# A change to a kernel

A Trainium2 kernel in raw Bass. Each change is traced through the code before it is run; then its result is given, and at the end why.

## The inputs

From the reference program:

~~~python
kernel_name = 'mk_flamingo_gated_d4_seqx_r4_61c94e'
~~~

The reference program's inputs, by name, type and shape:

~~~text
x: float32 [2, 1024, 256]
ctx_1024: float32 [2, 154, 256]
mask_BxS2_bk0: bool [2, 154]
g_xattn: float32 [4]
g_ffn: float32 [4]
L0_xattn_w_q: float32 [256, 256]
L0_xattn_w_k: float32 [256, 256]
L0_xattn_w_v: float32 [256, 256]
L0_ffn_Wr: float32 [256, 8]
L0_ffn_W1: float32 [8, 256, 1024]
L0_ffn_b1: float32 [8, 1024]
L0_ffn_W2: float32 [8, 1024, 256]
L0_ffn_b2: float32 [8, 256]
L1_xattn_ln_x_g: float32 [256]
L1_xattn_ln_x_b: float32 [256]
L1_xattn_ln_l_g: float32 [256]
L1_xattn_ln_l_b: float32 [256]
L1_xattn_q_gamma: float32 [64]
L1_xattn_k_gamma: float32 [64]
L1_xattn_W_q: float32 [256, 256]
L1_xattn_W_kv: float32 [256, 512]
L1_xattn_W_out: float32 [256, 256]
L1_xattn_b_out: float32 [256]
L1_ffn_W1: float32 [8, 256, 512]
L1_ffn_b1: float32 [8, 512]
L1_ffn_W3: float32 [8, 256, 512]
L1_ffn_b3: float32 [8, 512]
L1_ffn_W2: float32 [8, 512, 256]
L1_ffn_b2: float32 [8, 256]
L1_ffn_Wg: float32 [256, 8]
L1_ffn_bg: float32 [8]
L1_ffn_Wf: float32 [256, 256]
L1_ffn_bf: float32 [256]
L2_xattn_w_sim: float32 [768]
L2_xattn_b_sim: float32 [1]
L2_xattn_W_qv: float32 [1024, 256]
L2_xattn_b_qv: float32 [256]
L2_ffn_gate_w: float32 [8, 256]
L2_ffn_gate_b: float32 [8]
L2_ffn_rms_w: float32 [8]
L2_ffn_w1: float32 [8, 256, 512]
L2_ffn_b1: float32 [8, 512]
L2_ffn_w2: float32 [8, 512, 256]
L2_ffn_b2: float32 [8, 256]
L3_xattn_ln_g: float32 [256]
L3_xattn_ln_b: float32 [256]
L3_xattn_Wq: float32 [256, 1024]
L3_xattn_Wkv: float32 [256, 2048]
L3_xattn_Wm: float32 [256, 1024]
L3_xattn_Wo: float32 [1024, 256]
L3_xattn_bo: float32 [256]
L3_ffn_wg: float32 [32, 256]
L3_ffn_w1: float32 [32, 256, 256]
L3_ffn_w2: float32 [32, 256, 256]
L3_ffn_w3: float32 [32, 256, 256]
L3_ffn_sw1: float32 [256, 256]
L3_ffn_sw2: float32 [256, 256]
L3_ffn_sw3: float32 [256, 256]
~~~

## The kernel

This version passes the check below. Parts that the changes do not touch are left out, as marked.

~~~python
import collections
import itertools
from contextlib import ExitStack, contextmanager
import concourse.bass as bass
from concourse import mybir
F32 = mybir.dt.float32
F32R = mybir.dt.float32r
I32 = mybir.dt.int32
U32 = mybir.dt.uint32
ALU = mybir.AluOpType
ACT = mybir.ActivationFunctionType
AX = mybir.AxisListType
P = 128
BATCH, SEQ, D = 2, 1024, 256
TOKENS = BATCH * SEQ
TILES = TOKENS // P
BATCH_TILES = SEQ // P
DC = D // P
CTX = 154
CTX_FIRST = 78
CHUNKS = ((0, CTX_FIRST), (CTX_FIRST, CTX - CTX_FIRST))
EPS = 1e-5
TURN_BANKS = 4
class Steps:
    def __init__(self, engine, sem, first=0):
        self.engine, self.sem, self.first, self.n = engine, sem, first, 0
# ... lines 27 to 38 left out
ROOT_STEPS = 12
# ... lines 40 to 49 left out
def row_statistics(dve, chip, sem, first, source, twice=False, made=False):
    if not made:
        with dve.Fori(0, TILES // 4) as i:
            for u in range(4):
                dve.bn_stats(tile_of(chip.stats, i * 4 + u), tile_of(source, i * 4 + u)).then_inc(sem, 1)
        first += TILES
        dve.wait_ge(sem, first)
    aggregate(dve, sem, first, chip.stats[:], chip.mean[:], chip.inv_std[:],
              (chip.small_a[:], chip.small_b[:], chip.small_c[:]), twice)
# ... lines 59 to 65 stand in the diff
    dve.tensor_tensor(b, m2_even, m2_odd, ALU.add).then_inc(sem, 1)
    dve.wait_ge(sem, first + 3)
    step = Steps(dve, sem, first + 3)
    step(dve.tensor_scalar(mean, mean, 0.5, None, ALU.mult))
    step(dve.tensor_tensor(a, a, a, ALU.mult))
    step(dve.scalar_tensor_tensor(a, a, D / 4.0, b, ALU.mult, ALU.add))
    scale, eps = ((1.0 + EPS) / D, EPS * EPS) if twice else (1.0 / D, EPS)
    inverse_root(dve, step, inv_std, a, scale, eps, (b, c))
def normalize_dve(dve, chip, s, source):
# ... lines 75 to 90 stand in the diff
            act.copy(chip.xt[:, :, tokens],
                     psum[:, t % TURN_BANKS, 0:D].rearrange("p (c t) -> p c t", c=DC)).then_inc(s.turned_read, 1)
        else:
            for c in range(DC):
# ... lines 95 to 100 stand in the diff
def scope(nc, stack, stage, clear=True):
    def sb(name, shape, dtype=F32):
        return stack.enter_context(nc.sbuf_tensor(f"{stage}_{name}", shape, dtype))
    def psum(name, shape, dtype=F32):
        return stack.enter_context(nc.psum_tensor(f"{stage}_{name}", shape, dtype))
    semaphores = []
    def sem(name):
        semaphores.append(nc.alloc_semaphore(name=f"{stage}_{name}"))
        return semaphores[-1]
# ... lines 110 to 112 left out
        nc.all_engine_barrier()
# ... lines 114 to 137 stand in the diff
    with ExitStack() as stack:
        sb, psum, sem = scope(nc, stack, "setup")
        turned = psum("turned", [P, 4, 512])
        loaded, made, ident_made, ctx_turned, ctx_kept, tanh_done = (
            sem(n) for n in ("loaded", "made", "ident_made", "ctx_turned", "ctx_kept", "tanh_done"))
# ... lines 143 to 182 left out
def l0_attention(nc, chip, I):
    with ExitStack() as stack:
        sb, psum, sem = scope(nc, stack, "l0a")
        wq, wk, wv = (sb(n, [P, DC, D]) for n in ("wq", "wk", "wv"))
        wvt, wqk_t = sb("wvt", [P, DC, D]), sb("wqk_t", [P, DC, D])
        keys = sb("keys", [P, DC, BATCH * CTX])
        values = sb("values", [P, BATCH, 2, D])
        xt = sb("xt", [P, 2, BATCH, DC, P])
# ... lines 191 to 193 left out
        pa = psum("pa", [P, 2, 512])
        pb = psum("pb", [P, 2, 512])
        pc = psum("pc", [P, 2, 512])
        pd = psum("pd", [P, 2, 512])
        w_loaded, wv_turned, wv_kept, wqk_done, wqk_kept, keys_done, keys_kept = (sem(n) for n in (
            "w_loaded", "wv_turned", "wv_kept", "wqk_done", "wqk_kept", "keys_done", "keys_kept"))
        values_done, values_kept, norm_steps, staged, turned, xt_kept = (sem(n) for n in (
            "values_done", "values_kept", "norm_steps", "staged", "turned", "xt_kept"))
        scored, maxed, exped, probs_turned, probs_kept, out_done, factored, added = (sem(n) for n in (
# ... lines 203 to 214 stand in the diff
            for o in range(DC):
# ... lines 216 to 236 left out
            def turn(i):
# ... lines 238 to 244 left out
                ins.then_inc(turned, 1)
            def score(i):
                pe.wait_ge(xt_kept, i + 1)
                if i >= 2:
                    pe.wait_ge(exped, 2 * i - 2)
                for u in range(BATCH):
                    for c in range(DC):
                        ins = pe.matmul(pb[:, i % 2, u * CTX:(u + 1) * CTX], xt[:, i % 2, u, c, :], keys[:, c, u * CTX:(u + 1) * CTX],
                                        start=c == 0, stop=c == DC - 1)
                ins.then_inc(scored, 1)
# ... lines 255 to 277 left out
            for i in range(STEPS):
# ... lines 279 to 281 left out
                if i + 2 < STEPS:
# ... lines 283 to 288 stand in the diff
            act.wait_ge(wqk_done, 1)
            act.copy(wqk_t[:], pb[:, :, 0:D]).then_inc(wqk_kept, 1)
            act.wait_ge(keys_done, 1)
            act.mul(keys[:], pc[:, :, 0:BATCH * CTX], D ** -0.5).then_inc(keys_kept, 1)
            def keep(i):
                act.wait_ge(turned, i + 1)
# ... lines 295 to 314 left out
        def _(dve):
# ... lines 316 to 318 left out
            def normalize(i):
                for u in range(BATCH):
                    t = i + u * STEPS
                    dve.tensor_scalar(chip.xn[:, t, :], chip.x[:, t, :], chip.mean[:, t:t + 1], chip.inv_std[:, t:t + 1],
                                      ALU.subtract, ALU.mult).then_inc(staged, 1)
            def find_max(i):
                dve.wait_ge(scored, i + 1)
                if i >= 2:
                    dve.wait_ge(exped, 2 * i - 2)
                dve.tensor_reduce(neg_max[:, i % 2, :], pb[:, i % 2, 0:BATCH * CTX].rearrange("p (u k) -> p u k", u=BATCH),
                                  AX.X, ALU.max, negate=True).then_inc(maxed, 1)
            def make_factor(i):
                dve.wait_ge(exped, 2 * i + 2)
# ... lines 332 to 361 left out
            for i in range(STEPS):
# ... lines 363 to 366 left out
                if i + 3 < STEPS:
# ... lines 368 to 373 stand in the diff
def choose(dve, step, scores, onehot, order, value, best, drop):
    n = scores.shape[2]
# ... lines 376 to 418 left out
        yield engine.snap(g, min_val=1, max_val=max_tiles)
# ... lines 420 to 428 left out
    pool.iota(columns, [[1, columns.shape[1]]], base=0, channel_multiplier=0).then_inc(sem, 1)
# ... lines 430 to 445 left out
        ins = pe.matmul(out, at_lane[:, n, :], values[:, n, :], start=n == 0, stop=n == entries - 1)
# ... lines 447 to 485 left out
    rows = nc.dram_tensor("l0f_rows", [TOKENS + P, D], F32, kind="Internal").ap()
    sums = nc.dram_tensor("l0f_sums", [TOKENS + P, D], F32, kind="Internal").ap()
    with ExitStack() as stack:
        sb, psum, sem = scope(nc, stack, "l0f")
# ... lines 490 to 498 left out
        tiles, ends = sb("tiles", [P, E]), sb("ends", [P, E])
        tile_counts, later_tiles = sb("tile_counts", [P, E], I32), sb("later_tiles", [P, 1], I32)
        slot, lane, column_of = (sb(n, [P, TILES], I32) for n in ("slot", "lane", "column_of"))
        lanes, columns, ids, own = sb("lanes", [P, P], I32), sb("columns", [P, SLOT_TILES], I32), sb("ids", [P, TILES]), sb("own", [P, 1])
# ... lines 503 to 513 left out
        turn = TurnSemaphores(sem, "t")
# ... lines 515 to 521 left out
        w_loaded = [sem("w_loaded0"), sem("w_loaded1")]
# ... lines 523 to 710 left out
    rows = nc.dram_tensor("l1f_rows", [TOKENS + P, D], F32, kind="Internal").ap()
    outs = nc.dram_tensor("l1f_outs", [K * TOKENS + P, D], F32, kind="Internal").ap()
    with ExitStack() as stack:
        sb, psum, sem = scope(nc, stack, "l1f")
# ... lines 715 to 726 left out
        tiles, ends = sb("tiles", [P, E]), sb("ends", [P, E])
        tile_counts, later_tiles = sb("tile_counts", [P, E], I32), sb("later_tiles", [P, 1], I32)
        slot, lane, column_of = (sb(n, [P, ENTRIES], I32) for n in ("slot", "lane", "column_of"))
        lanes, columns, ids, own = sb("lanes", [P, P], I32), sb("columns", [P, SLOT_TILES], I32), sb("ids", [P, ENTRIES]), sb("own", [P, 1])
# ... lines 731 to 744 left out
        turn = TurnSemaphores(sem, "t")
# ... lines 746 to 753 left out
        w_loaded = [sem("w_loaded0"), sem("w_loaded1")]
# ... lines 755 to 1013 left out
def l2_attention(nc, chip, I):
    with ExitStack() as stack:
# ... lines 1016 to 1022 stand in the diff
        hq_t, xhq_t = sb("hq_t", [P, DC, TOKENS]), sb("xhq_t", [P, DC, TOKENS])
# ... lines 1024 to 1038 stand in the diff
            return tensor[:].rearrange("p (u i) d -> p u i d", u=BATCH)[:, :, i, :]
        def columns_of(tensor, i):
            return tensor[:].rearrange("p c (u i t) -> p u c i t", u=BATCH, t=P)[:, :, :, i, :]
        def in_bank(bank):
# ... lines 1043 to 1057 stand in the diff
            def turn(i):
                pe.wait_ge(staged, 2 * i + 2)
                if i >= 2:
                    pe.wait_ge(xt_kept, i - 1)
# ... lines 1062 to 1097 left out
            def multiply_out(i):
                if i == 0:
                    pe.wait_ge(w_loaded, 16)
                pe.wait_ge(hq_kept, i + 1)
                pe.wait_ge(xhq_kept, i + 1)
                if i >= 2:
                    pe.wait_ge(added, i - 1)
                for u in range(BATCH):
                    tokens = slice((i + u * STEPS) * P, (i + u * STEPS + 1) * P)
                    out = po[:, i % 2, u * D:(u + 1) * D]
                    for c in range(DC):
                        pe.matmul(out, hq_t[:, c, tokens], w[:, 1, c, :], start=c == 0, stop=False)
                    for c in range(DC):
                        ins = pe.matmul(out, xhq_t[:, c, tokens], w[:, 2, c, :], start=False, stop=c == DC - 1)
                ins.then_inc(out_done, 1)
# ... lines 1113 to 1116 left out
            for i in range(STEPS):
# ... lines 1118 to 1129 left out
                if i == STEPS - 1:
                    pe.wait_ge(min_steps, 2)
                    pe.matmul(pb[:, 0, 0:BATCH], chip.ones[0:1, :], batch_min[:], start=True, stop=True).then_inc(shift_done, 1)
# ... lines 1133 to 1146 stand in the diff
                for u in range(BATCH):
                    tokens = slice((i + u * STEPS) * P, (i + u * STEPS + 1) * P)
# ... lines 1149 to 1182 left out
        def _(pool):
            pool.wait_ge(gb_made, 1)
            for i in range(STEPS):
# ... lines 1186 to 1188 left out
                pool.wait_ge(xt_kept, i + 1)
                pool.wait_ge(hq_kept, i + 1)
                for u in range(BATCH):
                    tokens = slice((i + u * STEPS) * P, (i + u * STEPS + 1) * P)
                    ins = pool.tensor_tensor(xhq_t[:, :, tokens], hq_t[:, :, tokens], chip.xt[:, :, tokens], ALU.mult)
# ... lines 1194 to 1200 stand in the diff
                    dve.tensor_scalar(chip.xn[:, t, :], chip.x[:, t, :], chip.mean[:, t:t + 1], chip.inv_std[:, t:t + 1],
                                      ALU.subtract, ALU.mult).then_inc(staged, 1)
            def find_max(i):
                dve.wait_ge(scored, i + 1)
# ... lines 1205 to 1207 left out
            def scale(i):
# ... lines 1209 to 1226 left out
            def pair_moments(n):
                dve.wait_ge(added, n + 1)
# ... lines 1229 to 1244 stand in the diff
            for i in range(STEPS):
                if i + 1 < STEPS:
                    find_max(i + 1)
                else:
                    dve.wait_ge(maxed, STEPS)
# ... lines 1250 to 1254 left out
                else:
# ... lines 1256 to 1258 left out
                    step(dve.tensor_copy(shift[:], pb[:, 0, 0:BATCH]))
                if i >= 1:
# ... lines 1261 to 1266 stand in the diff
            step(dve.tensor_tensor(hc[:], pa[:, 1, BATCH:BATCH + BATCH * DC].rearrange("p (b c) -> p b c", b=BATCH), spread(inv_sums[:], DC), ALU.mult))
            dve.wait_ge(w_loaded, 16)
# ... lines 1269 to 1277 left out
def l2_ffn(nc, chip, I):
# ... lines 1279 to 1281 left out
    BLOCKS = TOKENS // BLOCK
    with ExitStack() as stack:
        sb, psum, sem = scope(nc, stack, "l2f")
# ... lines 1285 to 1296 left out
        turn = TurnSemaphores(sem, "t")
        (loaded, gate_turned, gate_kept, norm_steps, routed, squared, exped, route_steps, h_done, h_kept, pair_kept, y_done, y_kept, added) = (
            sem(n) for n in ("loaded", "gate_turned", "gate_kept", "norm_steps", "routed", "squared", "exped", "route_steps",
                             "h_done", "h_kept", "pair_kept", "y_done", "y_kept", "added"))
        w_hi_made, w_lo_made, x_hi_made, x_lo_made, lo_made, passed = (sem(n) for n in ("w_hi_made", "w_lo_made", "x_hi_made", "x_lo_made", "lo_made", "passed"))
        logits_made = sem("logits_made")
        w_loaded = [sem("w_loaded0"), sem("w_loaded1")]
# ... lines 1304 to 1334 left out
        def _(pe):
# ... lines 1336 to 1349 left out
            def run(i, more):
                first = more
# ... lines 1352 to 1367 left out
                def multiply_out(n):
                    u, b = n // BLOCKS, n % BLOCKS
                    at = i * (2 * BLOCKS) + n
                    pe.wait_ge(lo_made, at * FC + FC + FC)
                    for bank in range(2):
                        pe.wait_ge(y_kept, at * 2 + (bank + 1))
                        for half in range(2):
                            j = 2 * bank + half
                            for f in range(FC):
                                for part, (h, a) in enumerate(((hidden_hi, w_hi), (hidden_hi, w_lo), (hidden_lo, w_hi))):
                                    ins = pe.matmul(p_y[:, bank, half * D:(half + 1) * D], h[:, n % 2, f, j * P:(j + 1) * P],
                                                    a[:, u, 1, f * D:(f + 1) * D], start=f == 0 and part == 0,
                                                    stop=f == FC - 1 and part == 2)
                        ins.then_inc(y_done, 1)
# ... lines 1382 to 1493 left out
HEAD = 64
# ... lines 1495 to 1501 left out
Q_PARTS = ("q0", "q1", "k0", "k1", "kc")
V_PARTS = ("v0", "v1", "v2", "v3", "v4")
# ... lines 1504 to 1508 left out
    row, rows = CHUNKS[c - BATCH_TILES]
# ... lines 1510 to 1526 left out
        self.names, self.done, self.read, self.shift, self.maxima = names, done, read, shift, maxima
# ... lines 1528 to 1542 left out
        self.pairs_kept, self.side, self.last_t0 = pairs_kept, side, last_t0
# ... lines 1544 to 1551 left out
    side=dict(t1=7, nB=10, o0=12, o1=16, o2=24, t0=29, o3=32, nA=33, e0=37, e1=38),
# ... lines 1553 to 1558 left out
    side=dict(q0=1, q1=3, k0=4, k1=5, kc=6, v0=8, t1=9, o0=10, nB=11, v1=14, v2=17, o1=18, v3=25, v4=27, t0=29, nA=31, o2=34, o3=37, e0=38, e1=39),
# ... lines 1560 to 1564 left out
    def __init__(self, nc, sb, psum, sem, projected, gate, plan, out_t=None):
# ... lines 1566 to 1568 left out
        self.prepares = 8
# ... lines 1570 to 1575 left out
        self.pt = sb("pt", [P, self.pt_slots, BLOCK])
# ... lines 1577 to 1584 left out
        self.banks = banks = psum("banks", [P, 6, 512])
        self.s_bank, self.st_bank, self.o_bank = banks[:, 0:3, :], banks[:, 3:5, :], banks[:, 5, :]
        self.first_banks = (banks[:, 0:3, :], banks[:, 3:6, :])
        self.side = psum("side", [P, 2, 512])
        self.side_read = [sem("side_read0"), sem("side_read1")]
        self.prepared, self.side_done, self.hi_kept = sem("prepared"), sem("side_done"), sem("hi_kept")
        self.q_doubled, self.k_doubled = sem("q_doubled"), sem("k_doubled")
        self.scored, self.maxed, self.st_done, self.exped = sem("scored"), sem("maxed"), sem("st_done"), sem("exped")
# ... lines 1593 to 1597 left out
        self.parts = Q_PARTS + V_PARTS if projected else ()
        self.first_order = list(self.parts + ("nA",))
        self.order = self.by_slot(("nB", "t1", *self.parts, *FIRST_OUT, "t0", "nA", *LAST_OUT))
        self.prologue = Uses(self.first_order, 0, 0, 0, 0)
# ... lines 1602 to 1624 left out
        self.row, self.ones, self.columns = row, ones, columns
def attention_prepare(pool, chip, a):
    ones = lambda ap: pool.memset(ap.bitcast(F32), 1.0).then_inc(a.prepared, 1)
# ... lines 1628 to 1643 left out
        ins = pe.matmul(bank[h * HEAD:(h + 1) * HEAD, :], chip.ones[:, 0:HEAD], a.sums[:, b, h, :], start=True, stop=True)
# ... lines 1645 to 1647 left out
        ins = pe.matmul(bank[:, i * D:(i + 1) * D], a.out_t[:, parity, (t + i) * P:(t + i + 1) * P], w_out, start=True, stop=True)
    return ins
def side_pe(pe, chip, a, uses, name, unit, u, project):
    bank = a.side[:, uses.bank(name), :]
    if not (isinstance(unit, int) and uses is a.prologue and uses.read_before(name) == 0):
        pe.wait_ge(a.side_read[uses.bank(name)], uses.read_before(name))
    if name[0] == "n":
        b = "AB".index(name[1])
        pe.wait_ge(a.maxed, uses.maxima + (8 if b == 0 else 0))
        ins = pe.transpose(bank[0:8, 0:P], a.maxima[:, b * 8:b * 8 + 8], chip.ident[:])
    elif name in ("t0", "t1", "tr"):
        pe.wait_ge(a.summed, number(unit, {"t0": 0, "t1": -1, "tr": 1}[name]) * SUMS_OF_BLOCK + a.pairs_kept)
        ins = totals_pe(pe, chip, a, bank, 0 if name == "t0" else 1)
    elif name[0] == "o":
        j = int(name[1])
        if j == 0:
            pe.wait_ge(a.ot_done, number(unit, -2) + 3)
            project.w_out_ready(pe, unit, u)
        if j == 2:
            pe.wait_ge(a.ot_done, number(unit, -1) + 3)
        ins = out_pe(pe, a, bank, 1 - u, 2 * j, project.w_out(unit))
    elif name[0] == "e":
        j = int(name[1])
        if j == 0:
            pe.wait_ge(a.ot_done, number(unit, 0) + 3)
        if j == 2:
            pe.wait_ge(a.last_scaled, 1)
        project.w_out_ready(pe, unit + 1, 1 - u)
        ins = out_pe(pe, a, bank, u, 2 * j, project.w_out(unit + 1))
    else:
        ins = project.pe(pe, bank, name, unit, u)
    ins.then_inc(a.side_done, 1)
def scores_pe(pe, a, unit, u, m, mask, uses, project):
    h, t = maxima_tile(m)
    banks = a.s_bank if unit is not None else a.first_banks[m % 2]
    if m == 0:
        project.keys_ready(pe, 0 if unit is None else unit, uses)
        pe.wait_ge(a.q_doubled, 64 if unit is None else unit * 64 + 64)
    if unit is not None:
        pe.wait_ge(a.maxed, unit * 16 + m)
    elif m >= 2:
        pe.wait_ge(a.maxed, m - 1)
    lhs = a.q1[:, u, h, t * P:(t + 1) * P]
    for c in range(3):
        at, end = c * BLOCK, min((c + 1) * BLOCK, KEYS)
        masked = mask is not None and c == 2
        ins = pe.matmul(banks[:, c, 0:end - at], lhs, a.k1[:, u, h, at:end], start=True, stop=not masked)
        if masked:
            ins = pe.matmul(banks[:, c, 0:end - at], mask.ones[:], mask.row[:, u * CTX:(u + 1) * CTX], start=False, stop=True)
    ins.then_inc(a.scored, 1)
# ... lines 1698 to 1704 left out
    at = dict(a.plan.side)
# ... lines 1706 to 1708 left out
def attention_pe(pe, chip, a, unit, u, uses, project, mask=None, following=True):
    slots = side_slots(a, following)
    pe.wait_ge(a.k_doubled, unit * 96 + 96)
    for bank in range(2):
# ... lines 1713 to 1728 left out
        row, rows = key_chunk(c)
# ... lines 1730 to 1759 left out
def attention_act(act, a, unit, u, uses, scale, project, mask=None, following=True):
# ... lines 1761 to 1763 left out
        row, rows = key_chunk(c)
# ... lines 1765 to 1771 left out
        bias = mask.columns[0:rows, u * 2 + c - 8:u * 2 + c - 7] if mask is not None and c >= 8 else 0.0
# ... lines 1773 to 1799 left out
    bank = a.side[:, uses.bank(name), :]
# ... lines 1801 to 1811 left out
    to, columns = (a.q1 if name[0] == "q" else a.k1), part_columns(name)
# ... lines 1813 to 1816 left out
    bank = a.side[:, uses.bank(name), :]
# ... lines 1818 to 1827 left out
    columns = part_columns(name)
# ... lines 1829 to 1833 left out
        ins = dve.tensor_tensor(out, bank[hi, 0:columns.stop - columns.start], source[hi, u, h, columns].bitcast(F32), ALU.subtract)
    ins.then_inc(a.side_read[uses.bank(name)], 1)
def add_output(dve, chip, a, uses, name, u, last=False):
# ... lines 1837 to 1845 left out
    banks = a.s_bank if unit is not None else a.first_banks[m % 2]
# ... lines 1847 to 1852 left out
def attention_dve(dve, chip, a, unit, u, uses, project, following=True):
# ... lines 1854 to 1883 left out
    rows, slot = key_chunk(c)[1], a.pt_slot(u, 2 * pair)
# ... lines 1885 to 1912 left out
def attention_sync(sp, a, unit, u, following=True, extra=None):
# ... lines 1914 to 1942 left out
        columns = part_columns(name)
# ... lines 1944 to 1949 left out
def first_maxima_pe(pe, chip, a, project, mask=None):
    for name in a.parts:
        side_pe(pe, chip, a, a.prologue, name, 0, 0, project)
    for m in range(8):
        scores_pe(pe, a, None, 0, m, mask, a.prologue, project)
    side_pe(pe, chip, a, a.prologue, "nA", 0, 0, project)
    pe.wait_ge(a.prepared, a.prepares)
# ... lines 1957 to 1979 left out
def l1_attention(nc, chip, I):
    PAIRS = 2
    INNER = 2 * HEAD * PAIRS
# ... lines 1983 to 1986 left out
    with ExitStack() as kept_stack:
        sb, _, sem = scope(nc, kept_stack, "l1a")
# ... lines 1989 to 1994 left out
        q_t = chip.xt
        wo_loaded = sem("wo_loaded")
# ... lines 1997 to 2003 stand in the diff
            qk = sb("qk", [P, TILES + CT, 2 * INNER])
# ... lines 2005 to 2007 left out
            banks, pt, pc = psum("banks", [P, 4, 512]), psum("pt", [P, 2, 512]), psum("pc", [P, 2, 512])
# ... lines 2009 to 2019 stand in the diff
                return P if t < TILES else CHUNKS[t % 2][1]
            HALF = BATCH_TILES + 2
            GROUP = HALF // 2
# ... lines 2023 to 2040 stand in the diff
                j = n // 2 + 2
                return j if n % 2 == 0 and j < X_PAIRS else None
            @block.gpsimd
            def _(pool):
                pool.memset(c_stats[:], 0.0).then_inc(made, 1)
                pool.memset(sums[:], 1.0).then_inc(made, 1)
                pool.memset(mask_ones[:].bitcast(F32), 1.0).then_inc(made, 1)
                pool.memset(mask_row[:].bitcast(F32), 0.0).then_inc(made, 1)
                pool.wait_ge(c_staged, CT)
# ... lines 2050 to 2057 stand in the diff
                        pe.wait_ge(pair_kept, j - 1)
                    for c in range(DC):
# ... lines 2060 to 2070 left out
                    ins.then_inc(mask_done, 1)
# ... lines 2072 to 2079 stand in the diff
                        pe.wait_ge(c_kept, k - 1)
                    for c in range(DC):
                        ins = pe.transpose(pt[:, k % 2, c * P:c * P + rows], c_stage[0:rows, k, c * P:(c + 1) * P], chip.ident[0:rows, 0:rows])
                    ins.then_inc(c_turned, 1)
                def project_tile(n):
# ... lines 2085 to 2089 left out
                    if t < TILES:
                        pe.wait_ge(pair_kept, t // 2 + 1)
                        source, at, first = chip.xt, t * P, 0
                    else:
                        pe.wait_ge(c_kept, t - TILES + 1)
                        source, at, first = ctxn_t, (t - TILES) // 2 * CTX + CHUNKS[t % 2][0], INNER
# ... lines 2096 to 2127 left out
                for n in range(2 * HALF - GROUP - 2, 2 * HALF):
# ... lines 2129 to 2137 stand in the diff
                        ins = act.activation(chip.xt[:, c, 2 * j * P:2 * (j + 1) * P], pc[:, j % 2, 2 * c * P:2 * (c + 1) * P],
                                             ACT.Identity, bias=columns[:, 6 + c:7 + c], scale=columns[:, 4 + c:5 + c])
# ... lines 2140 to 2145 left out
                def keep_context(k):
# ... lines 2147 to 2149 left out
                    for c in range(DC):
                        ins = act.activation(ctxn_t[:, c, at:at + rows], pt[:, k % 2, c * P:c * P + rows], ACT.Identity,
                                             bias=columns[:, 2 + c:3 + c], scale=columns[:, c:c + 1])
                    ins.then_inc(c_kept, 1)
                def keep_tile(n):
                    t, bank = in_order[n], n % 2
                    rows, first = tile_rows(t), 0 if t < TILES else INNER
# ... lines 2157 to 2246 left out
        with ExitStack() as stack:
# ... lines 2248 to 2281 left out
            project = Projection(
# ... lines 2283 to 2320 left out
def l3_attention(nc, chip, I):
    PAIRS = 8
    INNER = 2 * HEAD * PAIRS
    SCALE = HEAD ** -0.5
    with ExitStack() as stack:
# ... lines 2326 to 2337 stand in the diff
                sp.dma_start(w[:, k, :, :], I[name].rearrange("(c p) n -> p c n", p=P)[:, :, bass.ds(pair * P + at, P)]).then_inc(w_loaded, 16)
        def load_w_out(sp, pair):
            sp.dma_start(wo[:], I["L3_xattn_Wo"][bass.ds(pair * P, P), :]).then_inc(wo_loaded, 16)
        def project_pe(pe, bank, name, unit, u):
            if name == "q0" and u == 0:
                first = isinstance(unit, int) and unit == 0
# ... lines 2344 to 2362 left out
        def w_out_ready(pe, unit, u):
            pe.wait_ge(wo_loaded, unit * 8 + (16 + 8 * u))
        def keys_ready(pe, unit, uses):
            for name in ("k1", "kc"):
                pe.wait_ge(a.side_read[uses.bank(name)], uses.read_with(name))
# ... lines 2368 to 2377 stand in the diff
            def cycle(unit, u, following, pair):
# ... lines 2379 to 2396 left out
            cycle(BATCH * PAIRS - 1, 1, False, None)
# ... lines 2398 to 2418 stand in the diff
            attention_units(act, PAIRS, lambda unit, u, following: attention_act(
                act, a, unit, u, (a.cycle if following else a.last)(unit), SCALE, project, following=following))
        @block.vector
# ... lines 2422 to 2431 stand in the diff
                dve, chip, a, unit, u, (a.cycle if following else a.last)(unit), project, following=following))
# ... lines 2433 to 2438 stand in the diff
            pool.wait_ge(a.prepared, a.prepares)
            pool.sem_inc(a.ot_done, 2)
            attention_units(pool, PAIRS, lambda unit, u, following: attention_pool(pool, a, unit, u))
def l3_ffn(nc, chip, I, out):
# ... lines 2443 to 2445 left out
    CAP = TOKENS * K * 5 // (E * 4)
    PIECES = ((0, P), (P, P), (2 * P, CAP - 2 * P))
    PIECE_COLUMNS, WHOLE = len(PIECES), 2
# ... lines 2449 to 2457 left out
    TOKEN_AT, WEIGHTS_AT, ROW = D, D + 4, D + 4 + E
    rows = nc.dram_tensor("l3f_rows", [TOKENS + PIECE_COLUMNS * P, ROW], F32, kind="Internal").ap()
    sums = out.rearrange("b s d -> (b s) d")
    with ExitStack() as stack:
# ... lines 2462 to 2484 left out
        x_rows, xt = sb("x_rows", [P, 2, WHOLE, ROW]), sb("xt", [P, DC, 2 * CAP])
# ... lines 2486 to 2499 left out
        w_loaded = [sem("w_loaded0"), sem("w_loaded1")]
# ... lines 2501 to 2888 left out
~~~

## The check

Each version is built for the chip and then run in the instruction-level simulator with its race detector on. The run must end, and the outputs must be finite and agree with the reference within bounds. A version can fail by a data race, a semaphore race, a deadlock, NaN or inf, wrong values, a read of memory that it has not written, or a refusal by the build. The simulator fills memory that was never written with NaN and refuses most reads of bytes that still belong to an earlier tile.

## Change 1, to the kernel above

~~~diff
--- before.py
+++ after.py
@@ -59,7 +59,7 @@
 def tile_moments(dve, chip, t):
     dve.bn_stats(chip.stats[:, t, :], chip.x[:, t, :])
 def aggregate(dve, sem, first, stats, mean, inv_std, small, twice=False):
-    mean_even, m2_even, mean_odd, m2_odd = (stats[:, :, k] for k in (1, 2, 4, 5))
+    mean_even, m2_even, mean_odd, m2_odd = (stats[(slice(None),) * (len(stats.shape) - 1) + (k,)] for k in (1, 2, 4, 5))
     a, b, c = small
     dve.tensor_tensor(mean, mean_even, mean_odd, ALU.add).then_inc(sem, 1)
     dve.tensor_tensor(a, mean_even, mean_odd, ALU.subtract).then_inc(sem, 1)
@@ -75,16 +75,16 @@
     for t in range(TILES):
         dve.tensor_scalar(chip.xn[:, t, :], source[:, t, :], chip.mean[:, t:t + 1], chip.inv_std[:, t:t + 1],
                           ALU.subtract, ALU.mult).then_inc(s.staged, 1)
-def turn_pe(pe, chip, s, psum):
-    for t in range(TILES):
+def turn_pe(pe, chip, s, psum, tiles=range(TILES)):
+    for t in tiles:
         pe.wait_ge(s.staged, t + 1)
         if t >= TURN_BANKS:
             pe.wait_ge(s.turned_read, t + 1 - TURN_BANKS)
         for c in range(DC):
             ins = pe.transpose(psum[:, t % TURN_BANKS, c * P:(c + 1) * P], chip.xn[:, t, c * P:(c + 1) * P], chip.ident[:])
         ins.then_inc(s.turned, 1)
-def turn_act(act, chip, s, psum, scale=None, bias=None):
-    for t in range(TILES):
+def turn_act(act, chip, s, psum, scale=None, bias=None, tiles=range(TILES)):
+    for t in tiles:
         act.wait_ge(s.turned, t + 1)
         tokens = slice(t * P, (t + 1) * P)
         if scale is None:
@@ -95,6 +95,13 @@
                 ins = act.activation(chip.xt[:, c, tokens], psum[:, t % TURN_BANKS, c * P:(c + 1) * P],
                                      ACT.Identity, bias=bias[:, c:c + 1], scale=scale[:, c:c + 1])
             ins.then_inc(s.turned_read, 1)
+def turn_dve(dve, chip, s, psum, scale, bias, tiles):
+    for t in tiles:
+        dve.wait_ge(s.turned, t + 1)
+        for c in range(DC):
+            ins = dve.tensor_scalar(chip.xt[:, c, t * P:(t + 1) * P], psum[:, t % TURN_BANKS, c * P:(c + 1) * P],
+                                    scale[:, c:c + 1], bias[:, c:c + 1], ALU.mult, ALU.add)
+        ins.then_inc(s.turned_read, 1)
 class TurnSemaphores:
     def __init__(self, sem, stage):
         self.staged, self.turned, self.turned_read = sem(f"{stage}_staged"), sem(f"{stage}_turned"), sem(f"{stage}_turned_read")
@@ -114,24 +121,26 @@
     if clear:
         stack.callback(release)
     return sb, psum, sem
+L1_COLUMNS, L2_COLUMNS, L3_COLUMNS = slice(0, 10), slice(10, 16), slice(16, 20)
+ROWS = 20
 class Chip:
     def __init__(self, nc, stack):
         sb, _, _ = scope(nc, stack, "chip", clear=False)
         self.x = sb("x", [P, TILES, D])
         self.xt = sb("xt", [P, DC, TOKENS])
-        self.stage = sb("stage", [P, 2, D])
         self.stats = sb("stats", [P, TILES, 6])
         self.mean = sb("mean", [P, TILES])
         self.inv_std = sb("inv_std", [P, TILES])
         self.small_a = sb("small_a", [P, TILES])
         self.small_b = sb("small_b", [P, TILES])
         self.small_c = sb("small_c", [P, TILES])
-        self.shift = sb("shift", [P, TILES])
         self.xn = sb("xn", [P, TILES, D])
         self.before = sb("before", [P, P])
         self.ident = sb("ident", [P, P])
         self.ones = sb("ones", [P, P])
         self.gates = sb("gates", [P, 8])
+        self.rows = sb("rows", [ROWS, P])
+        self.columns = sb("columns", [P, ROWS])
         self.ctx = sb("ctx", [P, BATCH, 2, D])
         self.ctxt = sb("ctxt", [P, DC, BATCH * CTX])
 def setup(nc, chip, I):
@@ -203,12 +212,23 @@
             "scored", "maxed", "exped", "probs_turned", "probs_kept", "out_done", "factored", "added"))
         block = stack.enter_context(nc.Block())
         STEPS = BATCH_TILES
+        ROWS_AT = 320
+        rows_loaded, rows_turned = sem("rows_loaded"), sem("rows_turned")
         def in_bank(bank):
             return bank.rearrange("p (u c t) -> p u c t", u=BATCH, c=DC)
         @block.sync
         def _(sp):
             for w, name in ((wv, "L0_xattn_w_v"), (wk, "L0_xattn_w_k"), (wq, "L0_xattn_w_q")):
                 sp.dma_start(w[:], I[name].rearrange("(c p) d -> p c d", p=P)).then_inc(w_loaded, 16)
+            for k, name in enumerate(("ln_x_g", "ln_x_b", "ln_l_g", "ln_l_b")):
+                sp.dma_start(chip.rows[2 * k:2 * k + 2, :], I["L1_xattn_" + name].rearrange("(c p) -> c p", p=P)).then_inc(rows_loaded, 16)
+            for k, name in enumerate(("q_gamma", "k_gamma")):
+                for h in range(2):
+                    sp.dma_start(chip.rows[8 + k:9 + k, h * HEAD:(h + 1) * HEAD],
+                                 I["L1_xattn_" + name].rearrange("(a d) -> a d", a=1)).then_inc(rows_loaded, 16)
+            sp.dma_start(chip.rows[10:16, :], I["L2_xattn_w_sim"].rearrange("(c p) -> c p", p=P)).then_inc(rows_loaded, 16)
+            for k, name in enumerate(("ln_g", "ln_b")):
+                sp.dma_start(chip.rows[16 + 2 * k:18 + 2 * k, :], I["L3_xattn_" + name].rearrange("(c p) -> c p", p=P)).then_inc(rows_loaded, 16)
         @block.tensor
         def _(pe):
             pe.wait_ge(w_loaded, 48)
@@ -283,6 +303,9 @@
                     turn(i + 2)
                 if i >= 1:
                     multiply_values(i - 1)
+                if i == 3:
+                    pe.wait_ge(rows_loaded, 11 * 16)
+                    pe.transpose(pb[:, 0, ROWS_AT:ROWS_AT + ROWS], chip.rows[:], chip.ident[0:ROWS, 0:ROWS]).then_inc(rows_turned, 1)
             multiply_values(STEPS - 1)
         @block.scalar
         def _(act):
@@ -368,6 +391,9 @@
                     normalize(i + 3)
                 if i >= 1:
                     add(i - 1)
+                if i == 4:
+                    dve.wait_ge(rows_turned, 1)
+                    dve.tensor_copy(chip.columns[:], pb[:, 0, ROWS_AT:ROWS_AT + ROWS])
             add(STEPS - 1)
 def spread(ap, n):
     return ap.unsqueeze(2).to_broadcast([ap.shape[0], ap.shape[1], n])
@@ -1016,7 +1042,7 @@
         sb, psum, sem = scope(nc, stack, "l2a")
         w = sb("w", [P, 4, DC, D])
         w_hc = sb("w_hc", [P, BATCH, DC, D])
-        wsim_rows, wsim = sb("wsim_rows", [6, P]), sb("wsim", [P, 6])
+        wsim = chip.columns[:, L2_COLUMNS]
         b_sim, b_qv = sb("b_sim", [1, 1]), sb("b_qv", [P, D])
         keys, column_term = sb("keys", [P, DC, BATCH * CTX]), sb("column_term", [1, BATCH * CTX])
         probs, probs_t = sb("probs", [P, 2, BATCH, CTX]), sb("probs_t", [P, 2, 2, BATCH, P])
@@ -1024,15 +1050,16 @@
         neg_max, attended = sb("neg_max", [P, TILES]), sb("attended", [P, TILES])
         total, factor = sb("total", [P, 2, BATCH]), sb("factor", [P, 2, BATCH])
         tile_min, batch_min, shift, sums, inv_sums = sb("tile_min", [P, 2]), sb("batch_min", [1, 2]), sb("shift", [P, 2]), sb("sums", [P, 2]), sb("inv_sums", [P, 2])
-        hc = sb("hc", [P, BATCH, DC])
+        hc, gathered = sb("hc", [P, BATCH, DC]), sb("gathered", [P, BATCH, D])
         pa, pb, po = psum("pa", [P, 2, 512]), psum("pb", [P, 2, 512]), psum("po", [P, 2, 512])
         pc, pd = psum("pc", [P, 512]), psum("pd", [P, 512])
-        (loaded, w_loaded, wsim_turned, wsim_kept, term_done, keys_kept, norm_steps, staged, turned, xt_kept, scored, maxed,
+        (loaded, w_loaded, term_done, keys_kept, norm_steps, staged, turned, xt_kept, scored, maxed,
          exped, scaled, probs_turned, probs_kept, hq_done, hq_kept, xhq_kept, min_turned, min_steps, shift_done, exp_done, hc_done,
          hc_steps, out_done, added, gb_made, biased) = (sem(n) for n in (
-            "loaded", "w_loaded", "wsim_turned", "wsim_kept", "term_done", "keys_kept", "norm_steps", "staged", "turned",
+            "loaded", "w_loaded", "term_done", "keys_kept", "norm_steps", "staged", "turned",
             "xt_kept", "scored", "maxed", "exped", "scaled", "probs_turned", "probs_kept", "hq_done", "hq_kept", "xhq_kept",
             "min_turned", "min_steps", "shift_done", "exp_done", "hc_done", "hc_steps", "out_done", "added", "gb_made", "biased"))
+        gather_steps = sem("gather_steps")
         block = stack.enter_context(nc.Block())
         STEPS = BATCH_TILES
         def pair(tensor, i):
@@ -1043,15 +1070,11 @@
             return bank.rearrange("p (u c t) -> p u c t", u=BATCH, c=DC)
         @block.sync
         def _(sp):
-            sp.dma_start(wsim_rows[:], I["L2_xattn_w_sim"].rearrange("(c p) -> c p", p=P)).then_inc(loaded, 16)
             sp.dma_start(b_sim[:], I["L2_xattn_b_sim"].rearrange("(a d) -> a d", a=1)).then_inc(loaded, 16)
             sp.dma_start(b_qv[:], I["L2_xattn_b_qv"].partition_broadcast(P)).then_inc(loaded, 16)
             sp.dma_start(w[:], I["L2_xattn_W_qv"].rearrange("(k c p) d -> p k c d", k=4, p=P)).then_inc(w_loaded, 16)
         @block.tensor
         def _(pe):
-            pe.wait_ge(loaded, 48)
-            pe.transpose(pa[:, 0, 0:6], wsim_rows[:], chip.ident[0:6, 0:6]).then_inc(wsim_turned, 1)
-            pe.wait_ge(wsim_kept, 1)
             for c in range(DC):
                 ins = pe.matmul(pb[0:1, 0, 0:BATCH * CTX], wsim[:, 2 + c:3 + c], chip.ctxt[:, c, :], start=c == 0, stop=c == DC - 1)
             ins.then_inc(term_done, 1)
@@ -1133,14 +1156,13 @@
                 multiply_values(i)
             pe.wait_ge(exp_done, BATCH)
             pe.matmul(pa[:, 1, 0:BATCH], chip.ones[:], sums[:], start=True, stop=True)
+            multiply_out(STEPS - 1)
+            pe.wait_ge(gather_steps, BATCH * STEPS)
             for b in range(BATCH):
                 for c in range(DC):
-                    for t in range(STEPS):
-                        at = b * STEPS + t
-                        ins = pe.matmul(pa[:, 1, BATCH + b * DC + c:BATCH + b * DC + c + 1], chip.xn[:, at, c * P:(c + 1) * P],
-                                        attended[:, at:at + 1], start=t == 0, stop=t == STEPS - 1)
+                    ins = pe.matmul(pa[:, 1, BATCH + b * DC + c:BATCH + b * DC + c + 1], gathered[:, b, c * P:(c + 1) * P],
+                                    chip.ones[:, 0:1], start=True, stop=True)
             ins.then_inc(hc_done, 1)
-            multiply_out(STEPS - 1)
             pe.wait_ge(hc_steps, 2 + BATCH * DC)
             for i in range(STEPS):
                 pe.wait_ge(added, STEPS + i - 1)
@@ -1194,7 +1216,24 @@
                 ins.then_inc(xhq_kept, 1)
         @block.vector
         def _(dve):
-            row_statistics(dve, chip, norm_steps, 0, chip.x)
+            EARLY, LATE = range(0, 2), range(2, STEPS)
+            def statistics(steps):
+                first = norm_count[0]
+                for i in steps:
+                    for u in range(BATCH):
+                        dve.bn_stats(chip.stats[:, i + u * STEPS, :], chip.x[:, i + u * STEPS, :]).then_inc(norm_steps, 1)
+                first += BATCH * len(steps)
+                dve.wait_ge(norm_steps, first)
+                of_steps = lambda tensor: tensor.rearrange("p (u i) -> p u i", u=BATCH)[:, :, steps.start:steps.stop]
+                stats = chip.stats[:].rearrange("p (u i) k -> p u i k", u=BATCH)[:, :, steps.start:steps.stop, :]
+                aggregate(dve, norm_steps, first, stats, of_steps(chip.mean[:]), of_steps(chip.inv_std[:]),
+                          tuple(of_steps(tensor[:]) for tensor in (chip.small_a, chip.small_b, chip.small_c)))
+                norm_count[0] = first + 6 + ROOT_STEPS
+            norm_count = [0]
+            for c in range(DC):
+                dve.tensor_scalar(keys[:, c, :], chip.ctxt[:, c, :], wsim[:, 4 + c:5 + c], wsim[:, c:c + 1],
+                                  ALU.mult, ALU.add).then_inc(keys_kept, 1)
+            statistics(EARLY)
             def normalize(i):
                 for u in range(BATCH):
                     t = i + u * STEPS
@@ -1229,16 +1268,12 @@
                 for u in range(BATCH):
                     tile_moments(dve, chip, n % STEPS + u * STEPS)
             normalize(0)
-            dve.wait_ge(wsim_turned, 1)
-            dve.tensor_copy(wsim[:], pa[:, 0, 0:6]).then_inc(wsim_kept, 1)
-            dve.wait_ge(wsim_kept, 1)
-            for c in range(DC):
-                dve.tensor_scalar(keys[:, c, :], chip.ctxt[:, c, :], wsim[:, 4 + c:5 + c], wsim[:, c:c + 1],
-                                  ALU.mult, ALU.add).then_inc(keys_kept, 1)
+            normalize(1)
+            dve.wait_ge(loaded, 32)
             dve.wait_ge(term_done, 1)
             dve.tensor_scalar(column_term[:], pb[0:1, 0, 0:BATCH * CTX], b_sim[:], None, ALU.add).then_inc(keys_kept, 1)
             dve.tensor_scalar(b_qv[:], b_qv[:], chip.gates[:, 2:3], None, ALU.mult).then_inc(gb_made, 1)
-            normalize(1)
+            statistics(LATE)
             find_max(0)
             normalize(2)
             scale(0)
@@ -1261,6 +1296,17 @@
                     add(i - 1)
                 if i + 3 < STEPS:
                     normalize(i + 3)
+            dve.wait_ge(exp_done, BATCH)
+            for t in range(STEPS):
+                for b in range(BATCH):
+                    at = b * STEPS + t
+                    if t == 0:
+                        ins = dve.tensor_scalar(gathered[:, b, :], chip.xn[:, at, :], attended[:, at:at + 1], None, ALU.mult)
+                    else:
+                        dve.wait_ge(gather_steps, t * BATCH + b - 1)
+                        ins = dve.scalar_tensor_tensor(gathered[:, b, :], chip.xn[:, at, :], attended[:, at:at + 1],
+                                                       gathered[:, b, :], ALU.mult, ALU.add)
+                    ins.then_inc(gather_steps, 1)
             dve.wait_ge(hc_done, 1)
             step = Steps(dve, hc_steps)
             step(dve.reciprocal(inv_sums[:], pa[:, 1, 0:BATCH]))
@@ -1997,7 +2043,7 @@
         with ExitStack() as stack:
             sb, psum, sem = scope(nc, stack, "l1p")
             w = sb("w", [P, DC, 3 * INNER])
-            rows_in, columns = sb("rows_in", [10, P]), sb("columns", [P, 10])
+            columns = chip.columns[:, L1_COLUMNS]
             gb = sb("gb", [P, D])
             c_stats, c_stage, ctxn_t = sb("c_stats", [P, CT, 6]), sb("c_stage", [P, CT, D]), sb("ctxn_t", [P, DC, BATCH * CTX])
             c_mean, c_inv, c_a, c_b, c_c = (sb(n, [P, CT]) for n in ("c_mean", "c_inv", "c_a", "c_b", "c_c"))
@@ -2009,11 +2055,11 @@
             pq, pv = banks[:, 0:2, :], banks[:, 2:4, :]
             turn = TurnSemaphores(sem, "t")
             pair_turned, pair_kept, mask_loaded, gb_loaded = (sem(n) for n in ("pair_turned", "pair_kept", "mask_loaded", "gb_loaded"))
-            (loaded, w_loaded, made, gb_made, norm_steps, c_steps, c_staged, rows_turned, rows_kept, c_turned, c_kept,
+            (w_loaded, made, gb_made, norm_steps, c_steps, c_staged, c_turned, c_kept,
              projected, qk_kept, squared, v_kept, root_steps, scaled, qk_turned, q_kept, kk_kept, mask_steps, mask_done, mask_kept) = (
                 sem(n) for n in (
-                    "loaded", "w_loaded", "made", "gb_made", "norm_steps", "c_steps", "c_staged", "rows_turned",
-                    "rows_kept", "c_turned", "c_kept", "projected", "qk_kept", "squared", "v_kept", "root_steps", "scaled",
+                    "w_loaded", "made", "gb_made", "norm_steps", "c_steps", "c_staged",
+                    "c_turned", "c_kept", "projected", "qk_kept", "squared", "v_kept", "root_steps", "scaled",
                     "qk_turned", "q_kept", "kk_kept", "mask_steps", "mask_done", "mask_kept"))
             block = stack.enter_context(nc.Block())
             def tile_rows(t):
@@ -2023,18 +2069,11 @@
             in_order = [t for b in range(BATCH) for t in (*range(b * BATCH_TILES, (b + 1) * BATCH_TILES), TILES + 2 * b, TILES + 2 * b + 1)]
             @block.sync
             def _(sp):
-                for k, name in enumerate(("ln_x_g", "ln_x_b", "ln_l_g", "ln_l_b")):
-                    sp.dma_start(rows_in[2 * k:2 * k + 2, :], I["L1_xattn_" + name].rearrange("(c p) -> c p", p=P)).then_inc(loaded, 16)
-                for k, name in enumerate(("q_gamma", "k_gamma")):
-                    for h in range(2):
-                        sp.dma_start(rows_in[8 + k:9 + k, h * HEAD:(h + 1) * HEAD],
-                                     I["L1_xattn_" + name].rearrange("(a d) -> a d", a=1)).then_inc(loaded, 16)
                 sp.dma_start(w[:, :, 0:INNER], I["L1_xattn_W_q"].rearrange("(c p) n -> p c n", p=P)).then_inc(w_loaded, 16)
                 sp.dma_start(w[:, :, INNER:3 * INNER], I["L1_xattn_W_kv"].rearrange("(c p) n -> p c n", p=P)).then_inc(w_loaded, 16)
                 sp.dma_start(mask_bytes[:], I["mask_BxS2_bk0"].rearrange("b c -> (b c)").rearrange("(a d) -> a d", a=1)).then_inc(mask_loaded, 16)
                 sp.dma_start(gb[:], I["L1_xattn_b_out"].partition_broadcast(P)).then_inc(gb_loaded, 16)
                 sp.dma_start(wo[:], I["L1_xattn_W_out"].rearrange("(c p) n -> p c n", p=P)).then_inc(wo_loaded, 16)
-            LOADED = 8 * 16
             X_PAIRS = TILES // 2
             MASK_AT, CTX_AT = 3, 5
             def pair_behind(n):
@@ -2050,8 +2089,6 @@
                 add_bias_pool(pool, chip, turn, gb_made, gb[:])
             @block.tensor
             def _(pe):
-                pe.wait_ge(loaded, LOADED)
-                pe.transpose(pt[:, 0, 0:10], rows_in[:], chip.ident[0:10, 0:10]).then_inc(rows_turned, 1)
                 def turn_pair(j):
                     pe.wait_ge(turn.staged, 2 * j + 2)
                     if j >= 2:
@@ -2072,8 +2109,6 @@
                 def turn_context(k):
                     rows = tile_rows(TILES + k)
                     pe.wait_ge(c_staged, k + 1)
-                    if k == 0:
-                        pe.wait_ge(rows_kept, 1)
                     if k == 1:
                         pe.wait_ge(mask_kept, CT)
                     if k >= 2:
@@ -2129,9 +2164,6 @@
                     turn_qk(n)
             @block.scalar
             def _(act):
-                act.wait_ge(rows_turned, 1)
-                act.copy(columns[:], pt[:, 0, 0:10]).then_inc(rows_kept, 1)
-                act.wait_ge(rows_kept, 1)
                 def keep_pair(j):
                     act.wait_ge(pair_turned, j + 1)
                     for c in range(DC):
@@ -2326,12 +2358,12 @@
         sb, psum, sem = scope(nc, stack, "l3a")
         w = sb("w", [P, 4, DC, P])
         wo = sb("wo", [P, D])
-        ln_rows, ln = sb("ln_rows", [2 * DC, P]), sb("ln", [P, 2 * DC])
+        ln = chip.columns[:, L3_COLUMNS]
         gb = sb("gb", [P, D])
         a = Attention(nc, sb, psum, sem, projected=True, gate=chip.gates[:, 3:4], plan=L3_PLAN)
         turn = TurnSemaphores(sem, "t")
-        loaded, norm_steps, gb_made, ln_turned, ln_kept, w_loaded, wo_loaded = (sem(n) for n in (
-            "loaded", "norm_steps", "gb_made", "ln_turned", "ln_kept", "w_loaded", "wo_loaded"))
+        loaded, norm_steps, gb_made, w_loaded, wo_loaded = (sem(n) for n in (
+            "loaded", "norm_steps", "gb_made", "w_loaded", "wo_loaded"))
         block = stack.enter_context(nc.Block())
         def load_weights(sp, pair):
             for k, (name, at) in enumerate((("L3_xattn_Wq", 0), ("L3_xattn_Wkv", 0), ("L3_xattn_Wkv", INNER), ("L3_xattn_Wm", 0))):
@@ -2368,10 +2400,11 @@
         project = Projection(pe=project_pe, act=None, dve=None, kept=None, keys_ready=keys_ready, w_out_ready=w_out_ready,
                                   w_out=lambda unit: wo[:],
                              values=lambda unit, u, c, h: a.v[0:key_chunk(c)[1], u, c, h, :])
+        FIRST_HALF = range(BATCH_TILES)
+        def second_tiles(j):
+            return range(BATCH_TILES + 2 * j, BATCH_TILES + 2 * j + 2)
         @block.sync
         def _(sp):
-            sp.dma_start(ln_rows[0:DC, :], I["L3_xattn_ln_g"].rearrange("(c p) -> c p", p=P)).then_inc(loaded, 16)
-            sp.dma_start(ln_rows[DC:2 * DC, :], I["L3_xattn_ln_b"].rearrange("(c p) -> c p", p=P)).then_inc(loaded, 16)
             sp.dma_start(gb[:], I["L3_xattn_bo"].partition_broadcast(P)).then_inc(loaded, 16)
             load_weights(sp, 0)
             load_w_out(sp, 0)
@@ -2398,21 +2431,26 @@
         @block.tensor
         def _(pe):
             pe.sem_inc(a.pv_done, a.pt_slots)
-            pe.wait_ge(loaded, 48)
-            pe.transpose(a.side[:, 0, 0:2 * DC], ln_rows[:], chip.ident[0:2 * DC, 0:2 * DC]).then_inc(ln_turned, 1)
-            turn_pe(pe, chip, turn, a.banks)
+            turn_pe(pe, chip, turn, a.banks, FIRST_HALF)
+            pe.wait_ge(turn.turned_read, BATCH_TILES)
+            pe.wait_ge(wo_loaded, 16)
+            for j, name in enumerate(Q_PARTS):
+                side_pe(pe, chip, a, a.prologue, name, 0, 0, project)
+                if j < len(Q_PARTS) - 1:
+                    turn_pe(pe, chip, turn, a.banks, second_tiles(j))
             pe.wait_ge(turn.turned_read, TILES)
-            pe.wait_ge(wo_loaded, 16)
-            first_maxima_pe(pe, chip, a, project)
+            for m in range(8):
+                if m < len(V_PARTS):
+                    side_pe(pe, chip, a, a.prologue, V_PARTS[m], 0, 0, project)
+                scores_pe(pe, a, None, 0, m, None, a.prologue, project)
+            side_pe(pe, chip, a, a.prologue, "nA", 0, 0, project)
+            pe.wait_ge(a.prepared, a.prepares)
             attention_units(pe, PAIRS, lambda unit, u, following: attention_pe(
                 pe, chip, a, unit, u, (a.cycle if following else a.last)(unit), project, following=following))
             attention_end_pe(pe, chip, a, BATCH * PAIRS - 1, project)
         @block.scalar
         def _(act):
-            act.wait_ge(ln_turned, 1)
-            act.copy(ln[:], a.side[:, 0, 0:2 * DC]).then_inc(ln_kept, 1)
-            act.wait_ge(ln_kept, 1)
-            turn_act(act, chip, turn, a.banks, scale=ln[:, 0:DC], bias=ln[:, DC:2 * DC])
+            turn_act(act, chip, turn, a.banks, ln[:, 0:DC], ln[:, DC:2 * DC], FIRST_HALF)
             for name in a.parts:
                 keep_part_act(act, a, a.prologue, name, 0, 0)
             attention_start_act(act, chip, a)
@@ -2422,10 +2460,12 @@
         def _(dve):
             row_statistics(dve, chip, norm_steps, 0, chip.x, twice=True, made=True)
             normalize_dve(dve, chip, turn, chip.x)
-            dve.wait_ge(loaded, 48)
+            dve.wait_ge(loaded, 16)
             dve.tensor_scalar(gb[:], gb[:], a.gate, None, ALU.mult).then_inc(gb_made, 1)
-            for name in a.parts:
+            for j, name in enumerate(Q_PARTS):
                 keep_part_dve(dve, a, a.prologue, name, 0, 0)
+                if j < len(Q_PARTS) - 1:
+                    turn_dve(dve, chip, turn, a.banks, ln[:, 0:DC], ln[:, DC:2 * DC], second_tiles(j))
             first_maxima_dve(dve, a)
             dve.wait_ge(gb_made, 1 + BIAS_STEPS)
             attention_units(dve, PAIRS, lambda unit, u, following: attention_dve(
@@ -2433,6 +2473,7 @@
             attention_end_dve(dve, chip, a, BATCH * PAIRS - 1)
         @block.gpsimd
         def _(pool):
+            pool.wait_ge(turn.staged, TILES)
             attention_prepare(pool, chip, a)
             add_bias_pool(pool, chip, turn, gb_made, gb[:])
             pool.wait_ge(gb_made, 1 + BIAS_STEPS)
~~~

### Trace

1. Hunks in order.
- `aggregate`: the last-axis index works for any rank.
- `turn_pe`, `turn_act`: a `tiles` argument; new `turn_dve` (PSUM to `chip.xt`, `turned_read`).
- `Chip`: drops `stage` (2048 B) and `shift` (64 B), adds `rows` [20,128] (512 B) and `columns` [128,20] (80 B).
- `l0_attention`: 11 DMAs into `chip.rows`, a transpose to `pb[:, 0, 320:340]` at i == 3, a DVE copy at i == 4.
- `l2_attention`: `wsim` becomes a view; split statistics; `gathered` and `gather_steps`; `multiply_out(7)` moved.
- `l1_attention`: local rows, the transpose and its waits go.
- `l3_attention`: `ln` is a view; the turn is split between ACT and DVE; V parts interleave with scores; a pool wait on `staged`.

2. DMA count in L0. Four layer-norm rows pairs, then 2 × 2 halves for the gammas, then one for `w_sim`, then two for L3: 4 + 4 + 1 + 2 = 11. `pe.wait_ge(rows_loaded, 11 * 16)` asks for 176, the full total. Rows written: 0–7, 8 and 9 in two halves of 64, 10–15, 16–19. All 20 rows by 128 columns are filled, matching slices 0:10, 10:16, 16:20.

3. Transpose legality. The input is [20,128], the identity `chip.ident[0:ROWS, 0:ROWS]` is [20,20], the output [128,20] fp32 in one bank. Bytes 1280 to 1359 of bank 0 lie above the scores, whose columns end at 2 × 154 = 308. Does its bit clearing spoil a score sum? PSUM flags in the Trainium skill say a start clears a bank's written-bits, not data. `score(i)` issues both c values for each u without another instruction between, so no score group is open at the end of loop trip 3.

4. Bank sharing in L0. Step 4 or step 6 scores also live in `pb[:, 0]`. `score(6)` waits on `xt_kept` 7 and `exped` 10; neither names the DVE copy at i == 4, which has no increment. So `score(6)` writes columns 0:308 of bank 0 while the copy may read 320:340. Likewise the transpose waits for only `rows_loaded`, while `find_max(4)` and the exp of step 4 may read bank 0; whether `score(4)` precedes it sits in lines 279 to 281, left out. By address no byte overlaps. By bank × quadrant, the skill's PSUM page warns that such overlap is an error on hardware. This remains the open risk: ordering is absent, and only disjoint addresses or timing separate the accesses.

5. Does the later consumer see `chip.columns`? It is read in L1, L2 and L3, in later scopes. The copy waits `rows_turned` 1, and `scope` places `nc.all_engine_barrier()` at its end in the printed part. Writer and reader names agree. `chip.stage` and `chip.shift` uses could only be in omitted lines.

6. L1 removal. Lost waits: `loaded` 128, `rows_turned`, `rows_kept`. They guarded the local rows, the PSUM transpose in `pt[:, 0, 0:10]` and the columns. With no transpose there, `turn_context(0)` has nothing in `pt` bank 0 to protect from that source; the mask wait at k == 1 remains. ACT reads `columns[:, 6 + c:7 + c]` within 0:10.

7. L2 start. DVE makes `keys` immediately: `wsim` and `ctxt` are earlier-stage data. `keys_kept` gets 2, then `column_term` after `loaded` 32 and `term_done` 1 makes 3, the same total as before. Only two DMAs increment `loaded`, 32. `b_qv` is read after that same wait.

8. L2 statistics. EARLY: four `bn_stats`, wait 4, `aggregate` starts from 4. It makes 3 + 3 + 12 increments, so `norm_count` is 22. LATE: 12 more, wait 34. Shapes: stats viewed as [P,2,2,6], the index tuple has three slices and k, giving [P,2,2], same as `of_steps(mean)`. LATE gives [P,2,6]. Tiles 0, 8, 1, 9 are ready for `normalize(0)` and `normalize(1)`; `normalize(2)` follows LATE. The body of the root is left out.

9. L2 gather. Trip t = 0 writes both b, counts 1 and 2. t = 1, b = 0 waits 1·2 + 0 − 1 = 1, the write of b = 0. t = 1, b = 1 waits 2. t = 7, b = 1 waits 14, which is the t = 6, b = 1 write. PE waits 16. `attended` is covered by `exp_done` 2. Product: `gathered` as stationary [128,128], `ones[:, 0:1]` moving, summing over partitions; same result as the removed sum up to rounding.

10. Is there a cycle through `multiply_out(7)`? It waits `added` 6; DVE's loop reaches `add(6)`, giving 7, before the gather. `hq_kept` and `xhq_kept` 8 come from ACT or DVE and pool inside their own loops. PE then waits for the gather, which needs only `exp_done` and itself. The later `added` wait at i = 0 is 7, met.

11. L3 turns. PE turns 0..7, ACT reads them, `turned_read` reaches 8 and PE waits for it. Then q0, tiles 8 and 9, q1, tiles 10 and 11, k0, 12 and 13, k1, 14 and 15, kc. Tile 12 asks `turned_read` 9; DVE read tile 8 after keeping q0. Could the mixed incrementers make a semaphore race? ACT's eight are observed before any second-half transpose, and DVE's follow `turned` 9, so sets never mix below a wait. The total is 16 for `wait_ge(turn.turned_read, TILES)`. Transposes use banks 0–3, projections use `side`.

12. L3 scores. Both `first_banks` sets are free after 16. `V_PARTS` keep their order against `first_order`, so side counts hold. In the L3 prologue DVE no longer calls `keep_part_dve` for V names; the printed tail is a low-part subtraction with `part_columns`, which fits q/k only, while ACT still walks `a.parts`. Lines 1818 to 1827 decide whether a V call did anything.

13. L3 operands. `turn_dve` takes one PSUM input and two fp32 [P,1] scalars and writes SBUF fp32, legal. `loaded` is now 16 with one DMA. Pool's `staged` 16 wait depends on DVE's normalization alone, so no cycle forms.

14. Space: L2 adds 2048 B and drops 536 B, while `Chip` drops a net 1520 B. No growth elsewhere.

15. Weighing. Counts, shapes and waits close. The riskiest access is the L0 use of `pb[:, 0, 320:340]`, closed by address through `0:BATCH * CTX` ending at 308, yet not by bank; a bank-level conflict would be the first failure. The V bookkeeping comes second. The forecast leans to a pass, with considerable doubt.

Verdict before the run: it passes the check (chance of passing: 60 in 100).

### Result

The version failed with a data race.

~~~text
PsumBankConflict: PSUM bank conflict (core 0): DVE READ(l0a_pb) and the earlier PE WRITE(l0a_pb) both use PSUM bank 2, partitions 0-31, and nothing orders them: the earlier instruction is PE instruction #101 and engine DVE is only synchronized with PE instructions through #88.
Prior Instruction I-273 :  PE Matmult wait:S[l0a_rows_loaded]>=176 out=[dt.float32@l0a_pb_set+320:[[1024, 128], [1, 20]]] in=[dt.float32@chip_ident_set:[[128, 20], [1, 20]], dt.float32@chip_rows_set:[[128, 20], [1, 128]]] start_tensor_calc=True stop_tensor_calc=True is_transpose=True tile_size=(32, 128) tile_position=(0, 0)  update:S[l0a_rows_turned]++1
Current Instruction I-599 : DVE TensorReduce wait:S[l0a_exped]>=6 out=[dt.float32@l0a_neg_max_set:[[4, 128], [1, 2]]] in=[dt.float32@l0a_pb_set:[[1024, 128], [154, 2], [1, 154]]] op=AluOpType.max axis=AxisListType.X negate=True  update:S[l0a_maxed]++1
~~~

## Trying a fix

Step 4 found it. DVE's `find_max(4)`, waiting `exped` 6, reads `pb[:, 0]` (PSUM bank 2) with no wait on PE's #101, the `rows_turned` transpose; DVE knows PE only through #88. Its copy against `score(6)` is the same slip. Both need an idle bank.

~~~diff
--- before.py
+++ after.py
@@ -304,8 +304,8 @@
                 if i >= 1:
                     multiply_values(i - 1)
-                if i == 3:
-                    pe.wait_ge(rows_loaded, 11 * 16)
-                    pe.transpose(pb[:, 0, ROWS_AT:ROWS_AT + ROWS], chip.rows[:], chip.ident[0:ROWS, 0:ROWS]).then_inc(rows_turned, 1)
             multiply_values(STEPS - 1)
+            pe.wait_ge(rows_loaded, 11 * 16)
+            pe.wait_ge(exped, 2 * STEPS)
+            pe.transpose(pb[:, 0, ROWS_AT:ROWS_AT + ROWS], chip.rows[:], chip.ident[0:ROWS, 0:ROWS]).then_inc(rows_turned, 1)
         @block.scalar
         def _(act):
@@ -392,8 +392,7 @@
                 if i >= 1:
                     add(i - 1)
-                if i == 4:
-                    dve.wait_ge(rows_turned, 1)
-                    dve.tensor_copy(chip.columns[:], pb[:, 0, ROWS_AT:ROWS_AT + ROWS])
             add(STEPS - 1)
+            dve.wait_ge(rows_turned, 1)
+            dve.tensor_copy(chip.columns[:], pb[:, 0, ROWS_AT:ROWS_AT + ROWS])
 def spread(ap, n):
     return ap.unsqueeze(2).to_broadcast([ap.shape[0], ap.shape[1], n])
~~~

At `exped` 16 every exponential has read its scores, and each followed its `find_max`, so the bank is idle when the transpose writes it. The copy waits for `rows_turned` and no score follows it. `add(STEPS - 1)` needs only work issued before the transpose, so no cycle forms. No space or total changes. The main risk is a fault in the later L2 or L3 hunks that the first failure hid. Chance of passing: 68 in 100.

The patched version passed the check.

The pass confirms that the moved transpose and copy leave no unordered access; no chip run was made. It is a cure, giving up the overlap with the loop's remaining trips. The end of the loop is not the only place with such an order: the transpose inside `score(4)`, before `scored` rises, with the copy in `find_max(4)`, before `maxed` rises, should also do if each exponential waits for `maxed`. The forecast's claims about `add(STEPS - 1)` and that each exponential followed its `find_max` rest on left-out lines. No run tested the copy's hunk alone.

## Why change 1 failed

The deciding rule, in the Trainium skill's PSUM page and in the message, is bank × 32-partition quadrant, not bytes. Before the change only the pipeline's own accesses met in this bank during the loop, ordered by `scored`, `maxed` and `exped`. On a chip that page gives `PSUM_COLLISION` and wrong reads when two such accesses overlap in time, and nothing in the failing version prevents that.

The trace in hindsight. Step 4 found the right place and stated the bank rule, but ended on "only disjoint addresses or timing separate the accesses". Step 15 then let `0:BATCH * CTX` close it "by address" and forecast a pass, although it expected a bank conflict as the first failure. That pass needed either a detector that compares bytes or an order that step 4 had already found absent.

The printed code was enough to doubt the pass, although the place of `score(4)` before the transpose rests on lines 279 to 281, left out. The message settles that place: `find_max(4)` waits for `scored` 5, yet DVE knows PE only through #88, before the transpose at #101. `find_max` has no wait on `rows_turned`, and the copy under `if i == 4` increments nothing, so no semaphore of its own reports to PE that it finished before `score(6)`.

The copy against `score(6)` is likely a second fault, not run to a message. The patched version lacks it: the copy follows the last score.

The other counts recheck: 176, 22 and 34, 14 and 16, 9.

To carry over. When a change puts an extra access by PE, DVE or ACT into spare columns of a PSUM bank already in a pipeline, check order against every other engine's access to that bank and quadrant, in both directions. Disjoint columns do not replace that order.
